# A change to a kernel

A Trainium2 kernel in raw Bass for eight cores. Each change is traced through the code before it is run; then its result is given, and at the end why.

## The inputs

From the reference program:

~~~python
kernel_name = 'mk_seq_preln_d1_jaxref_2048_12f9f8'
def setup_inputs(seed: int = 0):
    np.random.seed(seed)
    _w = jnp.asarray
    def _L0_attn_setup():
        import jax, jax.numpy as jnp
        import numpy as np
        D_MODEL = 2048
        NUM_HEADS = 32
        NUM_KV_HEADS = 8
        HEAD_DIM = D_MODEL // NUM_HEADS
        KV_DIM = NUM_KV_HEADS * HEAD_DIM
        key = jax.random.key(seed)
        ks = jax.random.split(key, 9)
        s = 1.0 / np.sqrt(D_MODEL)
        x = jax.random.normal(ks[0], (4, 1024, D_MODEL), dtype=jnp.float32)
        Wq = jax.random.uniform(ks[1], (D_MODEL, D_MODEL), jnp.float32, -s, s)
        bq = jax.random.uniform(ks[2], (D_MODEL,), jnp.float32, -s, s)
        Wk = jax.random.uniform(ks[3], (D_MODEL, KV_DIM), jnp.float32, -s, s)
        bk = jax.random.uniform(ks[4], (KV_DIM,), jnp.float32, -s, s)
        Wv = jax.random.uniform(ks[5], (D_MODEL, KV_DIM), jnp.float32, -s, s)
        bv = jax.random.uniform(ks[6], (KV_DIM,), jnp.float32, -s, s)
        Wo = jax.random.uniform(ks[7], (D_MODEL, D_MODEL), jnp.float32, -s, s)
        bo = jax.random.uniform(ks[8], (D_MODEL,), jnp.float32, -s, s)
        return {'x': x, 'Wq': Wq, 'bq': bq, 'Wk': Wk, 'bk': bk, 'Wv': Wv, 'bv': bv, 'Wo': Wo, 'bo': bo}
    _L0_attn_in = _L0_attn_setup()
    def _L0_ffn_setup():
        import jax, jax.numpy as jnp
        import numpy as np
        ZERO_POINT = 128.0
        def _dequant(wq, scale):
            return (wq.astype(jnp.float32) - ZERO_POINT) * scale[:, None]
        key = jax.random.key(seed)
        ks = jax.random.split(key, 7)
        H, I = (2048, 8192)
        B, S = (2, 2048)
        hidden_state = jax.random.normal(ks[0], (B, S, H), dtype=jnp.float32)
        gate_w = jax.random.randint(ks[1], (I, H), 0, 256, dtype=jnp.int32)
        up_w = jax.random.randint(ks[2], (I, H), 0, 256, dtype=jnp.int32)
        down_w = jax.random.randint(ks[3], (H, I), 0, 256, dtype=jnp.int32)
        gate_scale = jax.random.uniform(ks[4], (I,), dtype=jnp.float32) * 0.02
        up_scale = jax.random.uniform(ks[5], (I,), dtype=jnp.float32) * 0.02
        down_scale = jax.random.uniform(ks[6], (H,), dtype=jnp.float32) * 0.02
        return {'hidden_state': hidden_state, 'gate_w': gate_w, 'gate_scale': gate_scale, 'up_w': up_w, 'up_scale': up_scale, 'down_w': down_w, 'down_scale': down_scale}
    _L0_ffn_in = _L0_ffn_setup()
    _d = {
        "L0_attn_x": _L0_attn_in["x"],
        "L0_attn_Wq": _L0_attn_in["Wq"],
        "L0_attn_bq": _L0_attn_in["bq"],
        "L0_attn_Wk": _L0_attn_in["Wk"],
        "L0_attn_bk": _L0_attn_in["bk"],
        "L0_attn_Wv": _L0_attn_in["Wv"],
        "L0_attn_bv": _L0_attn_in["bv"],
        "L0_attn_Wo": _L0_attn_in["Wo"],
        "L0_attn_bo": _L0_attn_in["bo"],
        "L0_ffn_gate_w": _L0_ffn_in["gate_w"],
        "L0_ffn_gate_scale": _L0_ffn_in["gate_scale"],
        "L0_ffn_up_w": _L0_ffn_in["up_w"],
        "L0_ffn_up_scale": _L0_ffn_in["up_scale"],
        "L0_ffn_down_w": _L0_ffn_in["down_w"],
        "L0_ffn_down_scale": _L0_ffn_in["down_scale"],
    }
    _x0 = _d["L0_attn_x"]
    _d["L0_attn_x"] = jax.random.normal(jax.random.fold_in(jax.random.key(seed), 1), (4, 2048, 2048), dtype=_x0.dtype)
    del _x0
    return _d
~~~

## The kernel

This version passes the check below. Parts that the changes do not touch are left out, as marked.

~~~python
import numpy as np
import ml_dtypes
import concourse.bass as bass
import concourse.mybir as mybir
from concourse.bass_utils import run_bass_kernel_spmd
from contextlib import ExitStack
F32 = mybir.dt.float32
BF16 = mybir.dt.bfloat16
I32 = mybir.dt.int32
U8 = mybir.dt.uint8
AF = mybir.ActivationFunctionType
ALU = mybir.AluOpType
AX = mybir.AxisListType
P = 128
D = 2048
S = 2048
TOK = 1024
KVD = 512
NH, NKV, HD = 32, 8, 64
II = 8192
EPS = 1e-5
KB = 1024
ARENA_BYTES = 203 * KB
def _pair_of_head(h):
    j2, r = divmod(h, 8)
    if r < 4:
        return 4 * j2 + r, 0
    return 4 * j2 + (r - 4), 64
def _heads_of_pair(pj):
    j2, i = divmod(pj, 4)
    return 8 * j2 + i, 8 * j2 + 4 + i
def build_program():
    nc = bass.Bass("TRN2", target_bir_lowering=False)
    xt = nc.dram_tensor("xt", [S, D], F32, kind="ExternalInput")
    wq = nc.dram_tensor("wq", [16, P, D], F32, kind="ExternalInput")
    wk = nc.dram_tensor("wk", [P, II], F32, kind="ExternalInput")
    wv = nc.dram_tensor("wv", [P, II], F32, kind="ExternalInput")
    wo = nc.dram_tensor("wo", [4, P, II], F32, kind="ExternalInput")
    bq2 = nc.dram_tensor("bq2", [P, 16], F32, kind="ExternalInput")
    bk2 = nc.dram_tensor("bk2", [P, 4], F32, kind="ExternalInput")
    bvb = nc.dram_tensor("bvb", [P, KVD], F32, kind="ExternalInput")
    bob = nc.dram_tensor("bob", [P, D], F32, kind="ExternalInput")
    gwt = nc.dram_tensor("gwt", [32, P, 4096], I32, kind="ExternalInput")
    uwt = nc.dram_tensor("uwt", [32, P, 4096], I32, kind="ExternalInput")
    dwt = nc.dram_tensor("dwt", [4, 8, P, 4096], I32, kind="ExternalInput")
    gs2 = nc.dram_tensor("gs2", [P, 64], F32, kind="ExternalInput")
    us2 = nc.dram_tensor("us2", [P, 64], F32, kind="ExternalInput")
    dsb_d = nc.dram_tensor("dsb", [P, D], F32, kind="ExternalInput")
    ident_d = nc.dram_tensor("ident", [P, P], BF16, kind="ExternalInput")
    out_d = nc.dram_tensor("out", [TOK, D], F32, kind="ExternalOutput")
    x2d = nc.dram_tensor("x2d", [TOK, D], F32, kind="Internal")
    hmd = nc.dram_tensor("hmd", [12, P, D], BF16, kind="Internal")
    with ExitStack() as ctx:
        def sbuf(name, shape, dtype):
            return ctx.enter_context(nc.sbuf_tensor(name, shape, dtype))
        def psum(name, shape, dtype):
            return ctx.enter_context(nc.psum_tensor(name, shape, dtype))
        arena = sbuf("arena", [P, ARENA_BYTES], U8)
        vb = arena.bitcast(BF16)
        vf = arena.bitcast(F32)
        def bfv(off, cols):
            return vb[:, off // 2: off // 2 + cols]
        def f32v(off, cols):
            return vf[:, off // 4: off // 4 + cols]
# ... lines 65 to 73 left out
        PS_A = psum("PS_A", [P, 1024], F32)
        PS_B = psum("PS_B", [P, 1024], F32)
        PS_C = psum("PS_C", [P, 1024], F32)
        PS_D = psum("PS_D", [P, 1024], F32)
        PS_TR = PS_D.bitcast(BF16)
        SEM = {}
        for _s in (["XDC", "XDI", "BOB", "WK", "WV"]
# ... lines 81 to 90 left out
            SEM[_s] = ctx.enter_context(nc.semaphore(_s))
        PE = SEM["PE"]
        ACT = SEM["ACT"]
        DVE = SEM["DVE"]
        GP = SEM["GP"]
        EL = {"t": [], "v": [], "s": [], "y": [], "g": []}
        C = dict(pe=0, act=0, dve=0, gp=0)
        DC = {k: 0 for k in SEM}
        def y_dma(sname, out, in_):
            s = SEM[sname]
            EL["y"].append(lambda e, o=out, i=in_:
                           e.dma_start(o, i).then_inc(s, 16))
            DC[sname] += 16
            return DC[sname]
        def g_dma(sname, out, in_):
            s = SEM[sname]
            EL["g"].append(lambda e, o=out, i=in_:
                           e.dma_start(o, i).then_inc(s, 16))
            DC[sname] += 16
            return DC[sname]
        def _wait(lst, sem, val):
            if val > 0:
                if isinstance(sem, str):
                    sem = SEM[sem]
                lst.append(lambda e, s=sem, v=val: e.wait_ge(s, v))
        def t_wait(sem, val):
            _wait(EL["t"], sem, val)
        def v_wait(sem, val):
            _wait(EL["v"], sem, val)
        def s_wait(sem, val):
            _wait(EL["s"], sem, val)
        def y_wait(sem, val):
            _wait(EL["y"], sem, val)
        def g_wait(sem, val):
            _wait(EL["g"], sem, val)
        def mm(out, l, r, start, stop, inc=False, skip=False):
            if inc:
                C['pe'] += 1
                EL["t"].append(lambda e, o=out, ll=l, rr=r, a=start, b=stop, k=skip:
                               e.matmul(o, ll, rr, start=a, stop=b,
                                        skip_group_check=k).then_inc(PE, 1))
            else:
                EL["t"].append(lambda e, o=out, ll=l, rr=r, a=start, b=stop, k=skip:
                               e.matmul(o, ll, rr, start=a, stop=b,
                                        skip_group_check=k))
            return C['pe']
        def t_trans(out, in_, inc=False):
            if inc:
                C['pe'] += 1
                EL["t"].append(lambda e, o=out, i=in_:
                               e.transpose(o, i, identb[:]).then_inc(PE, 1))
            else:
                EL["t"].append(lambda e, o=out, i=in_:
                               e.transpose(o, i, identb[:]))
            return C['pe']
# ... lines 146 to 158 left out
        def v_op(name, *args, inc=False, chain=False):
            if chain:
                v_wait(DVE, C['dve'])
            if inc:
                C['dve'] += 1
                EL["v"].append(lambda e, n=name, a=args:
                               getattr(e, n)(*a).then_inc(DVE, 1))
            else:
                EL["v"].append(lambda e, n=name, a=args: getattr(e, n)(*a))
            return C['dve']
        def g_op(name, *args):
            C['gp'] += 1
            EL["g"].append(lambda e, n=name, a=args:
                           getattr(e, n)(*a).then_inc(GP, 1))
            return C['gp']
        HT_KB = {0: 82, 1: 0, 2: 66, 3: 130}
        def HT(b, c):
            return bfv((HT_KB[b] + c) * KB, 512)
        def HT_all(b):
            return bfv(HT_KB[b] * KB, 16 * 512).rearrange("p (c n) -> p c n", c=16)
        def KT(j2):
            return bfv((16 + 4 * j2) * KB, 2048)
        def V128(t):
            return bfv((32 + 2 * t) * KB, 1024)
        def CTXT(qh, dc):
            return bfv((66 + 16 * qh + dc) * KB, 512)
        WK = bfv(98 * KB, II)
        WV = bfv(114 * KB, II)
        def WQ(i):
            return bfv((130 + 4 * (i % 4)) * KB, D)
        XT_KB = [146, 154, 170, 178]
        def XT(g):
            return f32v(XT_KB[g % 4] * KB, D)
        def HB(g):
            return bfv((186 + 4 * (g % 3)) * KB, D)
        def PT(n):
            return bfv((146 + 2 * (n % 8)) * KB, 1024)
        def QT(grp, i):
            return bfv((162 + 4 * (grp % 2) + i) * KB, 512)
        def CTU(u):
            return f32v((170 + 4 * (u % 2)) * KB, 1024)
        REC = f32v(178 * KB, 1024)
        BOB = f32v(182 * KB, D)
        def XC(w):
            return f32v((190 + 2 * (w % 4)) * KB, 512)
        def half(ps, i):
            return ps[:, (i % 2) * 512:(i % 2) * 512 + 512]
# ... lines 206 to 210 left out
        ORDER = [8, 9, 10, 11, 12, 13, 14, 15, 0, 1, 2, 3, 4, 5, 6, 7]
        xd_x, dve_mv, act_r, dve_n, pe_tr = {}, {}, {}, {}, {}
        ev0, ev1, pe_v, dve_v1, pe_k, act_k = {}, {}, {}, {}, {}, {}
        xd_consts = [0]
        def ld_x(g):
            y_wait(DVE, dve_n.get(g - 4, 0))
            xd_x[g] = ("XD%d" % (g % 4), y_dma(
                "XD%d" % (g % 4), XT(g), xt[ORDER[g] * P:(ORDER[g] + 1) * P, :]))
            if g == 2:
                y_dma("XDC", bvbb[:], bvb[:])
            if g == 3:
                y_dma("XDC", bk2b[:], bk2[:])
                y_dma("XDC", bq2b[:], bq2[:])
                y_dma("XDC", gs2b[:], gs2[:])
                xd_consts[0] = y_dma("XDC", us2b[:], us2[:])
        def rstd(k):
            s_wait(DVE, dve_mv[k])
            s_act(mv[k % 8][:, 2:3], mv[k % 8][:, 1:2], AF.Ln,
                  bias=epsb[:], inc=True)
            act_r[k] = s_act(mv[k % 8][:, 3:4], mv[k % 8][:, 2:3], AF.Exp,
                             scale=-0.5, inc=True, chain=True)
        def normalise(k, dst, src):
            v_wait(ACT, act_r[k])
            dve_n[k] = v_op("tensor_scalar", dst, src, mv[k % 8][:, 0:1],
                            mv[k % 8][:, 3:4], ALU.subtract, ALU.mult, inc=True)
        def stats1(g):
            v_wait(*xd_x[g])
            for c in range(4):
                v_op("bn_stats", bns[g % 8][:, c * 6:(c + 1) * 6],
                     XT(g)[:, c * 512:(c + 1) * 512], inc=True)
            dve_mv[g] = v_op("bn_aggr", mv[g % 8][:, 0:2], bns[g % 8][:],
                             inc=True, chain=True)
            rstd(g)
        def norm1(g):
            v_wait(PE, pe_tr.get((g - 3, 1), 0))
            normalise(g, HB(g), XT(g))
        def tr1(g):
            if g == 0:
                t_wait("XDI", xd_ident)
            t_wait(DVE, dve_n[g])
            for h in range(2):
                if g:
                    t_wait(*((DVE, ev0[g - 1]), (ACT, ev1[g - 1]))[h])
                for c in range(8):
                    c8 = h * 8 + c
                    t_trans(PS_TR[:, h * 1024 + c * P:h * 1024 + (c + 1) * P],
                            HB(g)[:, c8 * P:(c8 + 1) * P], inc=(c == 7))
                pe_tr[(g, h)] = C['pe']
        def trdst(g, h):
            b, bt = divmod(ORDER[g], 4)
            return (HT_all(b)[:, h * 8:(h + 1) * 8, bt * P:(bt + 1) * P],
                    PS_TR[:, h * 1024:(h + 1) * 1024]
                    .rearrange("p (c n) -> p c n", c=8))
        def trev(g):
            v_wait(PE, pe_tr[(g, 0)])
            ev0[g] = v_op("tensor_copy", *trdst(g, 0), inc=True)
            s_wait(PE, pe_tr[(g, 1)])
            ev1[g] = s_act(*trdst(g, 1), AF.Copy, inc=True)
        def vproj(g):
            b, bt = divmod(ORDER[g], 4)
            if g == 0:
                t_wait("WV", wd_wv)
            t_wait(DVE, max(ev0[g], dve_v1.get(g - 2, 0)))
            t_wait(ACT, ev1[g])
            for c in range(16):
                mm(half(PS_A, g), HT(b, c)[:, bt * P:(bt + 1) * P],
                   WV[:, c * 512:(c + 1) * 512], start=(c == 0), stop=(c == 15),
                   inc=(c == 15))
            pe_v[g] = C['pe']
        def vev(g):
            if g == 0:
                v_wait("XDC", xd_consts[0])
            v_wait(PE, pe_v[g])
            dve_v1[g] = v_op(
                "tensor_add",
                V128(ORDER[g]).rearrange("p (k n) -> p k n", k=8)[:, :, 0:64],
                half(PS_A, g).rearrange("p (k n) -> p k n", k=8),
                bvbb.rearrange("p (k n) -> p k n", k=8), inc=True)
        def kproj(i):
            b, m = ORDER[4 * (i // 4)] // 4, i % 4
            if i == 0:
                t_wait("WK", wd_wk)
                s_wait("XDC", xd_consts[0])
            g = 4 * (i // 4) + 3
            t_wait(DVE, ev0[g])
            t_wait(ACT, max(ev1[g], act_k.get(i - 2, 0)))
            for c in range(16):
                mm(half(PS_B, i), WK[:, c * 512 + m * P:c * 512 + (m + 1) * P],
                   HT(b, c), start=(c == 0), stop=(c == 15), inc=(c == 15))
            pe_k[i] = C['pe']
        def kev(i):
            b, m = ORDER[4 * (i // 4)] // 4, i % 4
            s_wait(PE, pe_k[i])
            act_k[i] = s_act(KT(m)[:, b * 512:(b + 1) * 512], half(PS_B, i),
                             AF.Identity, bias=bk2b[:, m:m + 1], inc=True)
        QLOC = [0, 2, 1, 3]
        wd_wq, pe_q, dve_q = {}, {}, {}
        def qmi(k):
            return 4 * ((k // 4) % 4) + QLOC[k % 4]
        def ld_wq(k):
            wd_wq[k] = ("WQ%d" % (k % 4),
                        g_dma("WQ%d" % (k % 4), WQ(k), wq[qmi(k), :, :]))
        def q_mm(k, c, ps):
            mm(ps, WQ(k)[:, c * P:(c + 1) * P], HT(k // 16, c),
               start=(c == 0), stop=(c == 15), inc=(c == 15))
            pe_q[k] = C['pe']
        def q_ev(k, ps):
            v_wait(PE, pe_q[k])
            for hh in range(2):
                pj, base = _pair_of_head(2 * qmi(k) + hh)
                dve_q[k] = v_op(
                    "tensor_scalar_add", QT(k // 4, pj % 4)[base:base + 64, :],
                    ps[hh * 64:(hh + 1) * 64, :],
                    bq2b[hh * 64:(hh + 1) * 64, qmi(k):qmi(k) + 1], inc=(hh == 1))
# ... lines 325 to 377 left out
        def ld_wo(i, n, kb):
            wd_wo[i] = ("WO%d" % (i % 4), g_dma("WO%d" % (i % 4),
                                                bfv(kb * KB, II), wo[n, :, :]))
        units = [(qh, pj) for qh in range(2) for pj in range(16)]
        act_e, pe_s, pe_x, dve_ct, dve_nm = {}, {}, {}, {}, {}
        XSCHED = {4: [0], 5: [1, 2], 6: [3], 7: [4, 5]}
        for s_ in range(8, 18):
            XSCHED[s_] = [s_ - 2]
        def scores(n):
            u, kc = divmod(n, 16)
            qh, pj = units[u]
            j2, i = divmod(pj, 4)
            grp = u // 4
            ps = (PS_A, PS_B)[n % 2]
            if n == 0:
                t_wait(DVE, dve_0)
                t_wait(ACT, act_0)
            t_wait(ACT, act_e.get(n - 2, 0))
            if kc == 0 and i == 0 and grp:
                t_wait(DVE, dve_q[4 * grp + 3])
            mm(ps[:, 0:512], KT(j2)[0:64, kc * P:(kc + 1) * P],
               QT(grp, i)[0:64, :], start=True, stop=True)
            mm(ps[:, 512:1024], KT(j2)[64:128, kc * P:(kc + 1) * P],
               QT(grp, i)[64:128, :], start=True, stop=True, inc=True)
            pe_s[n] = C['pe']
            if n == 0:
                s_wait(DVE, dve_0)
            s_wait(PE, pe_s[n])
            act_e[n] = s_act(PT(n), ps[:], AF.Exp, scale=0.125, inc=True)
        def context(u, kc):
            j2 = units[u][1] // 4
            n = 16 * u + kc
            if n == 0:
                t_wait(GP, gp_ones)
            t_wait(ACT, act_e[n])
            if kc == 0:
                t_wait(DVE, dve_ct.get(u - 1, 0))
            for hh in range(2):
                mm(PS_C[:, hh * 512:(hh + 1) * 512],
                   V128(kc)[:, (2 * j2 + hh) * P:(2 * j2 + hh + 1) * P],
                   PT(n)[:, hh * 512:(hh + 1) * 512],
                   start=(kc == 0), stop=(kc == 15), inc=(hh == 1))
            pe_x[n] = C['pe']
        def divide(u):
            qh, pj = units[u]
            v_wait(PE, pe_x[16 * u + 15])
            v_wait(DVE, dve_nm.get(u - 2, 0))
            dve_ct[u] = v_op("tensor_copy", CTU(u), PS_C[:], inc=True)
            v_wait(DVE, max(dve_ct[u], dve_nm.get(u - 1, 0)))
            for hh in range(2):
                cs = slice(hh * 512, hh * 512 + 512)
                r = v_op("reciprocal", REC[0:64, cs], CTU(u)[64:128, cs], inc=True)
            for hh, h in enumerate(_heads_of_pair(pj)):
                cs = slice(hh * 512, hh * 512 + 512)
                b = (h % 2) * 64
                if hh == 0:
                    v_wait(DVE, r)
                dve_nm[u] = v_op("tensor_mul", CTXT(qh, h // 2)[b:b + 64, :],
                                 CTU(u)[0:64, cs], REC[0:64, cs], inc=True)
        fill_free = {}
        fill_n = [0]
        xd_xc, gp_xc, xd_x2c, pe_w, dve_w2, dve_bn = {}, {}, {}, {}, {}, {}
        def fill_bank():
            k = fill_n[0]
            fill_n[0] += 1
            if k >= 2:
                t_wait(DVE, fill_free[k - 2])
            return k, half(PS_D, k)
        def q_tile(k):
            f, ps = fill_bank()
            t_wait(*wd_wq[k])
            for c in range(16):
                q_mm(k, c, ps)
                if c == 15:
                    q_ev(k, ps)
                    fill_free[f] = dve_q[k]
                    if k + 4 < 32:
                        g_wait(PE, pe_q[k])
                        ld_wq(k + 4)
                    elif k == 31:
                        g_wait(PE, pe_q[k])
                        ld_wo(4, 0, 0)
                        ld_wo(5, 1, 130)
                yield
        def ld_xc(w):
            if w >= 4:
                y_wait("X2C%d" % (w % 4), xd_x2c[w - 4])
            n, tm = divmod(w, 4)
            xd_xc[w] = ("XC%d" % (w % 4), y_dma(
                "XC%d" % (w % 4), XC(w),
                xt[tm * P:(tm + 1) * P, n * 512:(n + 1) * 512]))
        def bo_xc(w):
            g_wait(*xd_xc[w])
            if w == 0:
                g_wait("BOB", xd_bob)
            n = w // 4
            gp_xc[w] = g_op("tensor_tensor", XC(w), XC(w),
                            BOB[:, n * 512:(n + 1) * 512], ALU.add)
        WO_KB = {0: 98, 1: 114, 2: 98, 3: 114}
        def w_tile(w):
            n, tm = divmod(w, 4)
            f, ps = fill_bank()
            bo_xc(w)
            t_wait(*wd_wo[n])
            t_wait(DVE, dve_nm[15])
            for dc in range(16):
                mm(ps, CTXT(0, dc)[:, tm * P:(tm + 1) * P],
                   bfv(WO_KB[n] * KB, II)[:, dc * 512:(dc + 1) * 512],
                   start=(dc == 0), stop=(dc == 15), inc=(dc == 15))
                if dc == 15:
                    pe_w[w] = C['pe']
                    v_wait(PE, pe_w[w])
                    v_wait(GP, gp_xc[w])
                    dve_w2[w] = v_op("tensor_tensor", XC(w), ps, XC(w), ALU.add,
                                     inc=True)
                    fill_free[f] = dve_w2[w]
                    v_wait(DVE, dve_w2[w])
                    dve_bn[w] = v_op("bn_stats", bns[tm][:, n * 6:(n + 1) * 6],
                                     XC(w), inc=True)
                    y_wait(DVE, dve_bn[w])
                    xd_x2c[w] = y_dma(
                        "X2C%d" % tm, x2d[tm * P:(tm + 1) * P,
                                          n * 512:(n + 1) * 512], XC(w))
                    if w + 4 < 16:
                        ld_xc(w + 4)
                    if w in (3, 7):
                        g_wait(PE, pe_w[w])
                        ld_wo(2 + w // 4, 2 + w // 4, WO_KB[2 + w // 4])
                yield
        def filler():
            for k in range(4, 20):
                yield from q_tile(k)
            k, w = 20, 0
            for pat in ("QQWQQWW", "QWQWQWQ", "QWQWQWQ", "WWWWWWW"):
                for c in pat:
                    if c == "Q":
                        yield from q_tile(k)
                        k += 1
                    else:
                        yield from w_tile(w)
                        w += 1
        F0 = [1, 1, 3, 2, 1, 0, 1, 0, 1, 1, 1, 1, 1, 1, 1, 0]
        F1 = [2, 1, 4, 4, 2, 0, 2, 0, 2, 2, 1, 2, 2, 1, 2, 1]
        FU0 = [0] * 8 + [2] * 8
        g_wait(PE, pe_0)
        ld_wo(0, 0, 98)
        ld_wo(1, 1, 114)
        fill = filler()
        for n in range(514):
            u, s = divmod(n, 16)
            if n < 512:
                scores(n)
            for uu, ss in ((u - 1, s + 16), (u, s)):
                if 0 <= uu < 32:
                    for kc in XSCHED.get(ss, ()):
                        context(uu, kc)
                        if kc == 15:
                            divide(uu)
            if n < 512:
                for _ in range((FU0 if u == 0 else F0 if u < 16 else F1)[s]):
                    next(fill)
            if n == 16 * 16:
                y_wait(PE, pe_0)
                for w in range(4):
                    ld_xc(w)
        for _ in fill:
            raise AssertionError
        def blk(kb, cols=512):
            return bfv(kb * KB, cols)
        SEQ = [0, 1, 4, 2, 5, 3, 6, 7]
        XR_KB = {0: 16, 1: 24, 4: 32, 2: 40, 5: 170, 3: 16, 6: 24, 7: 16}
        XR_PREV = {3: 0, 6: 1, 7: 3}
        def XR(tm):
            return f32v(XR_KB[tm] * KB, D)
        def HB2(tm):
            return bfv((198, 146)[SEQ.index(tm) % 2] * KB, D)
        XS_KB = {4: 32, 3: 40, 6: 48, 7: 56, 1: 150}
        def XS(j):
            return bfv(XS_KB[j] * KB, 4096)
        RAW_KB = [190, 98, 106, 114]
        def RAW(i):
            return bfv(RAW_KB[i % 4] * KB, 4096)
        SUM_KB = [158, 122]
        SUM_IDX = {5: 0, 1: 1, 2: 2, 7: 3, 6: 4}
        def SUM(i, j):
            return bfv((SUM_KB[i % 2] + 2 * SUM_IDX[j]) * KB, 1024)
        def WT(s):
            return f32v((132 + 4 * s) * KB, 512)
        def VT(s):
            return f32v((134 + 4 * s) * KB, 512)
        GS_IDX = {11: 0, 12: 1, 21: 2, 22: 3}
        def GSL(j):
            return bfv((140 + GS_IDX[j]) * KB, 512)
        PSALL = [PS_A, PS_B, PS_C, PS_D]
        def BK(i):
            return PSALL[i // 2][:, (i % 2) * 512:(i % 2) * 512 + 512]
        H2_KB = {(0, 0): 66, (1, 0): 74, (0, 1): 82, (1, 1): 90}
        def B_(hh, th):
            return bfv(H2_KB[(hh, th)] * KB, 4096).rearrange("p (c n) -> p c n", c=8)
        def xsv(j):
            return XS(j).rearrange("p (c n) -> p c n", c=8)
        hm_free = ([0 + 4 * i for i in range(8)] + [170 + 4 * i for i in range(5)])
        hm_home = {}
        for p_ in range(12):
            hm_home[p_] = [hm_free[p_] + b for b in range(4)]
        later = ([kb + b for kb in hm_free for b in range(4)]
                 + list(range(144, 150)) + [64, 65] + list(range(198, 203))
                 + list(range(74, 90)))
        late_first = later[48:] + later[:48]
        for p_ in range(12, 32):
            hm_home[p_] = late_first[4 * (p_ - 12):4 * (p_ - 12) + 4]
        reload_kb = [32 + 4 * i for i in range(8)] + [150 + 4 * i for i in range(4)]
        def HM(p, isub, th):
            return blk(hm_home[p][isub * 2 + th])
        raw_dma, pe_m, act_cen, dve_sum = {}, {}, {}, {}
        def load_raw(i):
            if i < 64:
                src = (gwt if i % 2 == 0 else uwt)[i // 2, :, :]
            else:
                src = dwt[(i - 64) // 8, DGRP[(i - 64) % 8], :, :]
            raw_dma[i] = ("RW%d" % (i % 4), g_dma("RW%d" % (i % 4), RAW(i), src))
        DGRP = [3, 4, 5, 6, 7, 0, 1, 2]
        def center(i, q):
            if q == 0:
                s_wait(*raw_dma[i])
            v = RAW(i)[:, q * 1024:(q + 1) * 1024]
            act_cen[i] = s_act(v, v, AF.Copy, bias=-128.0, inc=True)
        SUMS = {5: (0, 1, "add"), 1: (0, 3, "add"), 2: (2, 3, "add"),
                7: (1, 3, "subtract"), 6: (2, 0, "subtract")}
        def wsum(i, j):
            qa, qb, op = SUMS[j]
            v_wait(ACT, act_cen[i])
            v_wait(PE, pe_m.get((i - 2, j), 0))
            r = RAW(i)
            dve_sum[(i, j)] = v_op(
                "tensor_tensor", SUM(i, j), r[:, qa * 1024:(qa + 1) * 1024],
                r[:, qb * 1024:(qb + 1) * 1024], ALU_OF[op], inc=True)
        ALU_OF = {"add": ALU.add, "subtract": ALU.subtract}
        xd_xr, pe_wo, dve_x2, gp_xr, xd_x2o = {}, {}, {}, {}, {}
        pe_t2, act_t2, dve_xs = {}, {}, {}
        PS3 = [PS_A, PS_B, PS_C]
        WO2 = [bfv(kb * KB, II) for kb in (0, 130, 98, 114)]
        XRS = {16: 0, 24: 1, 32: 2, 40: 3, 170: 4}
        def n2(tm):
            return 16 + tm
        def ld_xr(tm):
            s = XRS[XR_KB[tm]]
            if tm == 0:
                y_wait(PE, pe_s[447])
            if tm == 1:
                y_wait(PE, pe_s[511])
            if tm in (4, 2):
                y_wait(PE, pe_x[511])
            if tm == 5:
                y_wait(DVE, dve_nm[31])
            if tm in XR_PREV:
                y_wait(DVE, dve_n[n2(XR_PREV[tm])])
            if tm < 4:
                y_wait("X2C%d" % tm, xd_x2c[12 + tm])
                src = x2d
            else:
                src = xt
            xd_xr[tm] = ("XR%d" % s, y_dma("XR%d" % s, XR(tm),
                                           src[tm * P:(tm + 1) * P, :]))
            if tm >= 4:
                g_wait(*xd_xr[tm])
                gp_xr[tm] = g_op("tensor_tensor", XR(tm), XR(tm), BOB, ALU.add)
        def wo_mm(tm, h, dcs):
            for dc in dcs:
                if tm == 4 and h == 0:
                    t_wait(DVE, dve_nm[31 if dc in (13, 15) else 30])
                for n in range(2):
                    mm(PS3[(2 * (tm - 4) + h) % 3][:, n * 512:n * 512 + 512],
                       CTXT(1, dc)[:, (tm - 4) * P:(tm - 3) * P],
                       WO2[2 * h + n][:, dc * 512:(dc + 1) * 512],
                       start=(dc == 0), stop=(dc == 15), inc=(dc == 15 and n == 1))
            pe_wo[(tm, h)] = C['pe']
        DC4 = [d for d in range(16) if d not in (13, 15)]
        def wo_tile(tm):
            if tm == 4:
                t_wait(ACT, act_e[511])
                t_wait(*wd_wo[4])
                t_wait(*wd_wo[5])
                wo_mm(4, 0, DC4)
                t_wait(*wd_wo[3])
                wo_mm(4, 1, DC4)
                wo_mm(4, 0, (13, 15))
                wo_mm(4, 1, (13, 15))
                return
            for h in range(2):
                idx = 2 * (tm - 4) + h
                t_wait(DVE, dve_ct[31] if idx == 2 else
                       dve_x2[(4 + (idx - 3) // 2, (idx - 3) % 2)])
                wo_mm(tm, h, range(16))
        def x2_tile(tm):
            for h in range(2):
                ps = PS3[(2 * (tm - 4) + h) % 3]
                v_wait(PE, pe_wo[(tm, h)])
                v_wait(GP, gp_xr[tm])
                sl = slice(h * 1024, h * 1024 + 1024)
                dve_x2[(tm, h)] = v_op("tensor_tensor", XR(tm)[:, sl], ps[:],
                                       XR(tm)[:, sl], ALU.add, inc=True)
                v_wait(DVE, dve_x2[(tm, h)])
                for c in (2 * h, 2 * h + 1):
                    bn = v_op("bn_stats", bns[tm][:, c * 6:(c + 1) * 6],
                              XR(tm)[:, c * 512:(c + 1) * 512], inc=True)
            y_wait(DVE, dve_x2[(tm, 1)])
            s = XRS[XR_KB[tm]]
            xd_x2o[tm] = y_dma("X2O%d" % s, x2d[tm * P:(tm + 1) * P, :], XR(tm))
            return bn
        def aggr2(tm, bn):
            v_wait(DVE, bn)
            dve_mv[n2(tm)] = v_op("bn_aggr", mv[tm][:, 0:2], bns[tm][:], inc=True)
            rstd(n2(tm))
        def norm2(tm):
            i = SEQ.index(tm)
            if tm < 4:
                v_wait(*xd_xr[tm])
            if i >= 2:
                v_wait(PE, pe_t2[(SEQ[i - 2], 1)])
            normalise(n2(tm), HB2(tm), XR(tm))
        def tr2(tm):
            i = SEQ.index(tm)
            t_wait(DVE, dve_n[n2(tm)])
            for h in range(2):
                if i:
                    t_wait(ACT, act_t2[(SEQ[i - 1], h)])
                else:
                    t_wait(DVE, max(fill_free.values()))
                for c in range(8):
                    c8 = h * 8 + c
                    t_trans(PS_TR[:, h * 1024 + c * P:h * 1024 + (c + 1) * P],
                            HB2(tm)[:, c8 * P:(c8 + 1) * P], inc=(c == 7))
                pe_t2[(tm, h)] = C['pe']
                s_wait(PE, pe_t2[(tm, h)])
                act_t2[(tm, h)] = s_act(
                    B_(h, tm // 4)[:, :, (tm % 4) * P:(tm % 4 + 1) * P],
                    PS_TR[:, h * 1024:(h + 1) * 1024]
                    .rearrange("p (c n) -> p c n", c=8), AF.Copy, inc=True)
        def xs_cols(tm):
            c = slice((tm - 4) * P, (tm - 3) * P)
            v_wait(ACT, act_t2[(tm, 1)] if tm < 7 else ev7["s"])
            for j, x, y, op in ((1, B_(0, 0), B_(1, 1), ALU.add),
                                (3, B_(0, 1), B_(1, 1), ALU.subtract),
                                (7, B_(1, 0), B_(1, 1), ALU.add),
                                (6, B_(0, 0), B_(0, 1), ALU.add)):
                dve_xs[j] = v_op("tensor_tensor", xsv(j)[:, :, c],
                                 x[:, :, c], y[:, :, c], op, inc=True)
        def tile7():
            for c in range(4):
                ps = PS3[(6 + c // 2) % 3][:, (c % 2) * 512:(c % 2) * 512 + 512]
                if c % 2 == 0:
                    t_wait(DVE, dve_x2[(5, 1) if c == 0 else (6, 0)])
                for dc in range(16):
                    mm(ps, CTXT(1, dc)[:, 384:512],
                       WO2[c][:, dc * 512:(dc + 1) * 512],
                       start=(dc == 0), stop=(dc == 15), inc=(dc == 15))
                v_wait(PE, C['pe'])
                v_wait(GP, gp_xr[7])
                v = XR(7)[:, c * 512:(c + 1) * 512]
                x2 = v_op("tensor_tensor", v, ps, v, ALU.add, inc=True)
                v_wait(DVE, x2)
                bn = v_op("bn_stats", bns[7][:, c * 6:(c + 1) * 6], v, inc=True)
                if c == 1:
                    fill_gap()
            pe_wo[(7, 1)] = C['pe']
            dve_x2[(7, 1)] = x2
            aggr2(7, bn)
            y_wait(DVE, x2)
            s_ = XRS[XR_KB[7]]
            xd_x2o[7] = y_dma("X2O%d" % s_, x2d[7 * P:8 * P, :], XR(7))
        def fill_gap():
            xs_cols(5)
            v_wait(ACT, act_t2[(3, 1)])
            dve_xs[4] = v_op("tensor_tensor", xsv(4), B_(1, 0), B_(0, 0),
                             ALU.subtract, inc=True)
        def norm7():
            v_wait(ACT, act_r[n2(7)])
            v_wait(PE, pe_t2[(6 - 1, 1)])
            n = {}
            for h in (1, 0):
                sl = slice(h * 1024, h * 1024 + 1024)
                n[h] = v_op("tensor_scalar", HB2(7)[:, sl], XR(7)[:, sl],
                            mv[7][:, 0:1], mv[7][:, 3:4], ALU.subtract, ALU.mult,
                            inc=True)
            for h in (1, 0):
                t_wait(DVE, n[h])
                t_wait(ACT, act_t2[(6, h)])
                for c in range(8):
                    c8 = h * 8 + c
                    t_trans(PS_TR[:, h * 1024 + c * P:h * 1024 + (c + 1) * P],
                            HB2(7)[:, c8 * P:(c8 + 1) * P], inc=(c == 7))
                pe_t2[(7, h)] = C['pe']
                dst = B_(h, 1)[:, :, 384:512]
                src = PS_TR[:, h * 1024:(h + 1) * 1024] \
                    .rearrange("p (c n) -> p c n", c=8)
                if h == 1:
                    v_wait(PE, pe_t2[(7, h)])
                    ev7["v"] = v_op("tensor_copy", dst, src, inc=True)
                else:
                    s_wait(PE, pe_t2[(7, h)])
                    ev7["s"] = s_act(dst, src, AF.Copy, inc=True)
        ev7 = {}
        for tm in (0, 1, 4, 2, 5):
            ld_xr(tm)
        for tm in range(4):
            aggr2(tm, dve_bn[12 + tm])
        norm2(0)
        ld_xr(3)
        norm2(1)
        ld_xr(6)
        wo_tile(4)
        tr2(0)
        tr2(1)
        for i in range(4):
            g_wait("X2C%d" % i, xd_x2c[12 + i])
        g_wait(PE, pe_wo[(4, 1)])
        load_raw(0)
        aggr2(4, x2_tile(4))
        norm2(2)
        norm2(4)
        wo_tile(5)
        tr2(4)
        tr2(2)
        aggr2(5, x2_tile(5))
        norm2(3)
        ld_xr(7)
        norm2(5)
        xs_cols(4)
        wo_tile(6)
        tr2(5)
        tr2(3)
        aggr2(6, x2_tile(6))
        norm2(6)
        for q in range(4):
            center(0, q)
        tile7()
        tr2(6)
        g_wait(PE, pe_wo[(7, 1)])
        for i in range(1, 4):
            load_raw(i)
        t_wait(ACT, act_cen[0])
        t_wait(DVE, max(dve_xs[4], dve_x2[(6, 1)]))
        B11 = [blk(66 + c) for c in range(8)]
        B22 = [blk(90 + c) for c in range(8)]
        def xop(j):
            if j == 2:
                return B11
            if j == 5:
                return B22
            return [XS(j)[:, c * 512:(c + 1) * 512] for c in range(8)]
        def wop(u, j):
            if j == 3:
                src = RAW(u)[:, 0:1024]
            elif j == 4:
                src = RAW(u)[:, 3072:4096]
            else:
                src = SUM(u, j)
            return [src[:, c * P:(c + 1) * P] for c in range(8)]
        xops = {j: xop(j) for j in range(1, 8)}
        act_s5, act_g, dve_w, dve_v, dve_v2 = {}, {}, {}, {}, {}
        dve_t11, dve_t22, dve_hm = {}, {}, {}
        xd_hsp, xd_hrl = {}, {}
        def product(u, j, bank, first, last):
            w = wop(u, j)
            for c in range(8):
                mm(BK(bank), w[c], xops[j][c], start=(first and c == 0),
                   stop=(c == 7), inc=(c == 7), skip=not first)
            pe_m[(u, j)] = C['pe']
        def gu_unit(u):
            p, up = divmod(u, 2)
            ba, bd, be = 3 * up, 3 * up + 1, 3 * up + 2
            W, V = WT(up), VT(up)
            def sums(j):
                if u + 1 < 64:
                    wsum(u + 1, j)
            def cen(q):
                center(u + 2, q)
            def hmid(pos, isub, th, src, ready):
                v_wait(ACT, act_g[(p, pos)])
                if pos == 12 and p == 0:
                    for tm in (4, 5, 6, 7):
                        v_wait("X2O%d" % XRS[XR_KB[tm]], xd_x2o[tm])
                    v_wait(GP, gp_xr[7])
                if pos == 12 and p in hm_war:
                    v_wait("HSP", hm_war[p])
                dve_hm[(p, pos)] = v_op(
                    "scalar_tensor_tensor", HM(p, isub, th), src,
                    us2b[:, 2 * p + isub:2 * p + isub + 1], GSL(pos),
                    ALU.mult, ALU.mult, inc=True)
            def gate(pos, isub, src):
                if p > 0:
                    s_wait(DVE, dve_hm[(p - 1, pos)])
                act_g[(p, pos)] = s_act(
                    GSL(pos), src, AF.Silu,
                    scale=gs2b[:, 2 * p + isub:2 * p + isub + 1], inc=True)
            if u == 0:
                product(0, 4, bd, True, False)
                norm7()
                xs_cols(6)
                v_wait(DVE, ev7["v"])
                xs_cols(7)
                for j in (5, 1, 2, 7, 6):
                    wsum(0, j)
                t_wait(DVE, ev7["v"])
            t_wait(DVE, max(dve_sum[(u, 5)], dve_t22.get(u - 2, 0)))
            product(u, 5, be, True, False)
            s_wait(PE, pe_m[(u, 5)])
            if u >= 2:
                if up:
                    s_wait(DVE, dve_hm[(p - 1, 11)])
                else:
                    s_wait(DVE, dve_t11[u - 2])
            act_s5[u] = s_act(W, BK(be), AF.Copy, inc=True)
            if u == 0:
                for q in range(4):
                    center(1, q)
            t_wait(ACT, act_cen[u])
            t_wait(DVE, dve_v2.get(u - 2, 0))
            if u:
                product(u, 4, bd, True, False)
            v_wait(ACT, act_s5[u])
            v_wait(PE, pe_m[(u, 4)])
            dve_w[u] = v_op("tensor_tensor", W, BK(bd), W, ALU.subtract, inc=True)
            sums(5)
            cen(0)
            cen(1)
            t_wait(DVE, max(dve_sum[(u, 1)], dve_t11.get(u - 2, 0), dve_xs[1]))
            product(u, 1, ba, True, False)
            v_wait(PE, pe_m[(u, 1)])
            v_wait(DVE, dve_w[u])
            if u >= 2 and not up:
                v_wait(ACT, act_g[(p - 1, 22)])
            dve_v[u] = v_op("tensor_tensor", V, BK(ba), W, ALU.add, inc=True)
            sums(1)
            t_wait(ACT, act_s5[u])
            product(u, 3, be, False, False)
            if up:
                v_wait(PE, pe_m[(u, 3)])
                hmid(12, 0, 1, BK(be), None)
            else:
                s_wait(PE, pe_m[(u, 3)])
                gate(12, 0, BK(be))
            sums(2)
            cen(2)
            t_wait(DVE, max(dve_w[u], dve_sum[(u, 2)]))
            product(u, 2, bd, False, True)
            if up:
                v_wait(PE, pe_m[(u, 2)])
                hmid(21, 1, 0, BK(bd), None)
            else:
                s_wait(PE, pe_m[(u, 2)])
                gate(21, 1, BK(bd))
                v_wait(ACT, act_g[(p, 21)])
            v_wait(DVE, dve_v[u])
            dve_v2[u] = v_op("tensor_tensor", V, V, BK(bd), ALU.subtract, inc=True)
            sums(7)
            cen(3)
            t_wait(DVE, max(dve_v[u], dve_sum[(u, 7)]))
            product(u, 7, ba, False, True)
            v_wait(PE, pe_m[(u, 7)])
            dve_t11[u] = v_op("tensor_tensor", W, BK(ba), W, ALU.add, inc=True)
            sums(6)
            if up:
                v_wait(DVE, dve_t11[u])
                hmid(11, 0, 0, W, None)
            else:
                s_wait(DVE, dve_t11[u])
                gate(11, 0, W)
            t_wait(DVE, dve_sum[(u, 6)])
            if up:
                t_wait(DVE, dve_hm[(p, 12)])
            else:
                t_wait(ACT, act_g[(p, 12)])
            product(u, 6, be, False, True)
            v_wait(PE, pe_m[(u, 6)])
            v_wait(DVE, dve_v2[u])
            dve_t22[u] = v_op("tensor_tensor", V, V, BK(be), ALU.add, inc=True)
            if up:
                v_wait(DVE, dve_t22[u])
                hmid(22, 1, 1, V, None)
            else:
                s_wait(DVE, dve_t22[u])
                gate(22, 1, V)
            if u + 4 < 96:
                g_wait(PE, pe_m[(u, 3)])
                g_wait(DVE, dve_sum[(u, 6)])
                load_raw(u + 4)
            if up and p < 12:
                y_wait(DVE, dve_hm[(p, 22)])
                y_wait(DVE, dve_hm[(p, 11)])
                xd_hsp[p] = y_dma("HSP", hmd[p, :, :], blk(hm_home[p][0], 2048))
        hm_war = {}
        for p in range(32):
            if p == 12:
                for p_ in range(12, 32):
                    hm_war[p_] = xd_hsp[11]
            gu_unit(2 * p)
            gu_unit(2 * p + 1)
        DSBv = f32v(122 * KB, D)
        y_wait(PE, pe_m[(63, 6)])
        xd_dsb = y_dma("DSB", DSBv, dsb_d[:])
        y_wait("HSP", xd_hsp[11])
        for p in range(12):
            xd_hrl[p // 4] = y_dma("HRL%d" % (p // 4), blk(reload_kb[p], 2048),
                                   hmd[p, :, :])
            hm_home[p] = [reload_kb[p] + b for b in range(4)]
        def X2P(tm):
            return f32v(((66 if tm < 4 else 82) + 2 * tm) * KB, 512)
        def TD(i):
            return f32v((132 + 2 * (i % 2)) * KB, 512)
        xd_xp, xd_op, dve_ev, pe_dn = {}, {}, {}, {}
        def ld_x2(q, tm):
            if q == 0:
                if tm == 0:
                    y_wait(PE, pe_m[(63, 2)])
            else:
                y_wait("OP%d" % tm, xd_op[(q - 1, tm)])
            xd_xp[(q, tm)] = y_dma(
                "XP%d" % tm, X2P(tm),
                x2d[tm * P:(tm + 1) * P, q * 512:(q + 1) * 512])
        for tm in range(8):
            ld_x2(0, tm)
        for c in range(32):
            q, cc = divmod(c, 8)
            grp = DGRP[cc]
            i = 64 + c
            t_wait(ACT, act_cen[i])
            if q == 0 and cc >= 5:
                t_wait("HRL%d" % (cc - 5), xd_hrl[cc - 5])
            if q == 0 and cc < 5:
                t_wait(DVE, dve_hm[(4 * grp + 3, 22)])
            for tm in range(8):
                if cc == 0:
                    if q == 0:
                        t_wait(DVE, dve_t22[62 if tm < 3 else 63])
                    else:
                        t_wait(DVE, dve_ev[(q - 1, tm)])
                for k in range(8):
                    pr, isub = 4 * grp + k // 2, k % 2
                    mm(BK(tm), HM(pr, isub, tm // 4)[:, (tm % 4) * P:
                                                     (tm % 4 + 1) * P],
                       RAW(i)[:, k * 512:(k + 1) * 512],
                       start=(cc == 0 and k == 0), stop=(cc == 7 and k == 7),
                       inc=(k == 7))
                if cc == 7:
                    v_wait(PE, C['pe'])
                    if q == 0 and tm == 0:
                        v_wait("DSB", xd_dsb)
                    n = 8 * q + tm
                    v_op("tensor_tensor", TD(n), BK(tm),
                         DSBv[:, q * 512:(q + 1) * 512], ALU.mult, inc=True)
                    v_wait("XP%d" % tm, xd_xp[(q, tm)])
                    v = X2P(tm)
                    dve_ev[(q, tm)] = v_op(
                        "tensor_tensor", v, v, TD(n), ALU.add,
                        inc=True, chain=True)
                    y_wait(DVE, dve_ev[(q, tm)])
                    xd_op[(q, tm)] = y_dma(
                        "OP%d" % tm,
                        out_d[tm * P:(tm + 1) * P, q * 512:(q + 1) * 512], v)
            pe_dn[c] = C['pe']
            if c + 4 < 32:
                g_wait(PE, pe_dn[c])
                load_raw(i + 4)
            if c + 2 < 32:
                for k in range(4):
                    center(i + 2, k)
            if cc == 7 and q < 3:
                for tm in range(8):
                    ld_x2(q + 1, tm)
        for tm in range(8):
            y_wait("OP%d" % tm, xd_op[(3, tm)])
        return _finish(nc, EL)
def _finish(nc, EL):
    with nc.Block() as block:
        @block.tensor
        def _(eng):
            for f in EL["t"]:
                f(eng)
        @block.vector
        def _(eng):
            for f in EL["v"]:
                f(eng)
        @block.scalar
        def _(eng):
            for f in EL["s"]:
                f(eng)
        @block.sync
        def _(eng):
            for f in EL["y"]:
                f(eng)
        @block.gpsimd
        def _(eng):
            for f in EL["g"]:
                f(eng)
    return nc
_cache = {}
def _get_program():
    if "p" not in _cache:
        _cache["p"] = build_program()
    return _cache["p"]
# ... lines 1080 to 1127 left out
def kernel(**inputs):
    nc = _get_program()
    in_maps = make_in_maps(inputs)
    res = run_bass_kernel_spmd(nc, in_maps, core_ids=list(range(8)))
    out = np.empty((4, S, D), np.float32)
    for c in range(8):
        b, half = divmod(c, 2)
        out[b, half * TOK:(half + 1) * TOK] = res.results[c]["out"]
    return out
~~~

## The check

Each version is built for the chip and then run in the instruction-level simulator with its race detector on. The run must end, and the outputs must be finite and agree with the reference within bounds. A version can fail by a data race, a semaphore race, a deadlock, NaN or inf, wrong values, a read of memory that it has not written, or a refusal by the build. The simulator fills memory that was never written with NaN and refuses most reads of bytes that still belong to an earlier tile.

## Change 1, to the kernel above

~~~diff
--- before.py
+++ after.py
@@ -545,7 +545,7 @@
         def blk(kb, cols=512):
             return bfv(kb * KB, cols)
         SEQ = [0, 1, 4, 2, 5, 3, 6, 7]
-        XR_KB = {0: 16, 1: 24, 4: 32, 2: 40, 5: 170, 3: 16, 6: 24, 7: 16}
+        XR_KB = {0: 16, 1: 24, 4: 56, 2: 40, 5: 170, 3: 16, 6: 24, 7: 16}
         XR_PREV = {3: 0, 6: 1, 7: 3}
         def XR(tm):
             return f32v(XR_KB[tm] * KB, D)
@@ -617,7 +617,7 @@
         pe_t2, act_t2, dve_xs = {}, {}, {}
         PS3 = [PS_A, PS_B, PS_C]
         WO2 = [bfv(kb * KB, II) for kb in (0, 130, 98, 114)]
-        XRS = {16: 0, 24: 1, 32: 2, 40: 3, 170: 4}
+        XRS = {16: 0, 24: 1, 56: 2, 40: 3, 170: 4}
         def n2(tm):
             return 16 + tm
         def ld_xr(tm):
@@ -717,6 +717,9 @@
         def xs_cols(tm):
             c = slice((tm - 4) * P, (tm - 3) * P)
             v_wait(ACT, act_t2[(tm, 1)] if tm < 7 else ev7["s"])
+            if tm == 4:
+                v_wait(DVE, dve_n[n2(4)])
+                v_wait("X2O2", xd_x2o[4])
             for j, x, y, op in ((1, B_(0, 0), B_(1, 1), ALU.add),
                                 (3, B_(0, 1), B_(1, 1), ALU.subtract),
                                 (7, B_(1, 0), B_(1, 1), ALU.add),
@@ -739,17 +742,23 @@
                 v_wait(DVE, x2)
                 bn = v_op("bn_stats", bns[7][:, c * 6:(c + 1) * 6], v, inc=True)
                 if c == 1:
-                    fill_gap()
+                    xs4_cols(3)
+                    wsum(0, 5)
+                    tr2(6)
+                if c == 2:
+                    xs_cols(6)
             pe_wo[(7, 1)] = C['pe']
             dve_x2[(7, 1)] = x2
             aggr2(7, bn)
+            wsum(0, 1)
             y_wait(DVE, x2)
             s_ = XRS[XR_KB[7]]
             xd_x2o[7] = y_dma("X2O%d" % s_, x2d[7 * P:8 * P, :], XR(7))
-        def fill_gap():
-            xs_cols(5)
-            v_wait(ACT, act_t2[(3, 1)])
-            dve_xs[4] = v_op("tensor_tensor", xsv(4), B_(1, 0), B_(0, 0),
+        def xs4_cols(tm):
+            c = slice(tm * P, (tm + 1) * P)
+            v_wait(ACT, act_t2[(tm, 1)])
+            dve_xs[4] = v_op("tensor_tensor", xsv(4)[:, :, c],
+                             B_(1, 0)[:, :, c], B_(0, 0)[:, :, c],
                              ALU.subtract, inc=True)
         def norm7():
             v_wait(ACT, act_r[n2(7)])
@@ -796,6 +805,8 @@
         aggr2(4, x2_tile(4))
         norm2(2)
         norm2(4)
+        xs4_cols(0)
+        xs4_cols(1)
         wo_tile(5)
         tr2(4)
         tr2(2)
@@ -804,15 +815,16 @@
         ld_xr(7)
         norm2(5)
         xs_cols(4)
+        xs4_cols(2)
         wo_tile(6)
         tr2(5)
         tr2(3)
         aggr2(6, x2_tile(6))
+        xs_cols(5)
         norm2(6)
         for q in range(4):
             center(0, q)
         tile7()
-        tr2(6)
         g_wait(PE, pe_wo[(7, 1)])
         for i in range(1, 4):
             load_raw(i)
@@ -874,10 +886,9 @@
             if u == 0:
                 product(0, 4, bd, True, False)
                 norm7()
-                xs_cols(6)
                 v_wait(DVE, ev7["v"])
                 xs_cols(7)
-                for j in (5, 1, 2, 7, 6):
+                for j in (2, 7, 6):
                     wsum(0, j)
                 t_wait(DVE, ev7["v"])
             t_wait(DVE, max(dve_sum[(u, 5)], dve_t22.get(u - 2, 0)))
~~~

### Trace

1. The diff, in order.
- `XR_KB[4]` goes from 32 to 56, and the `XRS` key from 32 to 56. XR(4) moves to bytes 56-64 KB, and its semaphores stay XR2 and X2O2.
- `xs_cols(4)` gains DVE waits on `dve_n[n2(4)]` and X2O2.
- `tile7`: after c==1 it runs `xs4_cols(3)`, `wsum(0, 5)`, `tr2(6)`; after c==2, `xs_cols(6)`; after `aggr2(7)`, `wsum(0, 1)`.
- `fill_gap` becomes `xs4_cols(tm)`, which writes one 128-column slice of XS(4).
- The main sequence gains `xs4_cols(0)`, `(1)`, `(2)` and `xs_cols(5)`, and loses `tr2(6)` after `tile7`.
- `gu_unit(0)` loses `xs_cols(6)` and the sums for j=5 and j=1.

2. XR(4) at 56-64 KB. The earlier owner is V128(12..15), at 32+2t KB. `ld_xr(4)` keeps `y_wait(PE, pe_x[511])`, the last context matmul, so the load is ordered. XR(2) at 40-48 and XR(5) at 170-178 do not meet it. The next owner is XS(7) at 56 KB, first written by `xs_cols(4)`. The readers of XR(4) are `norm2(4)` and the store to x2d. The new lines wait for both: `v_wait(DVE, dve_n[n2(4)])` and `v_wait("X2O2", xd_x2o[4])`. Only tm=4 uses slot 2, so that value is 16, one full DMA increment. The GP add is ordered earlier by `v_wait(GP, gp_xr[4])` in `x2_tile(4)`. Closed.

3. Can the X2O2 wait deadlock? On the sync queue the store follows the loads of tiles 3 and 6 (waits on `dve_n` of tiles 0 and 1) and `y_wait(DVE, dve_x2[(4, 1)])`. All of those DVE ops precede `xs_cols(4)`. No cycle.

4. XS(4) at 32-40 KB is now written early by `xs4_cols(0)` and `(1)`. The old bytes are V128(0..3). DVE has already passed `v_wait(PE, pe_wo[(4, h)])`, which lies after `pe_x[511]` in the PE count. Nothing loads XR at 32 KB any more. The sources, B_(0,0) and B_(1,0) columns 0:128 and 128:256, come from `tr2(0)` and `tr2(1)`, and `v_wait(ACT, act_t2[(tm, 1)])` covers both halves. `xs4_cols(2)` follows `tr2(2)`, and `xs4_cols(3)` follows `tr2(3)`. All four slices are written before the final `dve_xs[4]`.

5. `xs_cols(5)` after `x2_tile(6)`: `tr2(5)` has been emitted, and column 1 of B_(0,0) and B_(1,0) came from `tr2(1)`. Its destinations lie in XS regions whose first slice `xs_cols(4)` already wrote. Closed.

6. `tr2(6)` inside `tile7`. It evicts into B_(h,1) columns 256:384, over CTXT(1,·) columns 256:384, which `wo_tile(6)` has finished reading. `tile7` reads columns 384:512, which are disjoint. Its DVE wait is for `norm2(6)`, emitted before `tile7`; its ACT waits are for the evictions of tile 3. PS_TR is PS_D, while `tile7` accumulates in PS_A (c=0,1) and PS_B (c=2,3), so no bank is shared. `xs_cols(6)` after c==2 waits on ACT evictions whose PE work is placed before c==2. No cycle.

7. `wsum(0, 5)` waits on `act_cen[0]`, set before `tile7`. Those centres wait on RW0, and `load_raw(0)` needs only `pe_wo[(4,1)]` and X2C, so no later DVE work is involved. SUM(0,5) is 158-160 KB and SUM(0,1) 160-162 KB, old PT space last read at `pe_x[511]`. XS(1) ends at 158 KB. Closed.

8. Banks at unit 0: ba=0, bd=1, be=2. `product(0, 4)` starts bank 1 after `t_wait(DVE, max(dve_xs[4], dve_x2[(6, 1)]))`. `dve_xs[4]` now comes from `xs4_cols(3)`, after the c=1 add that drains bank 1. `product(0, 5)` waits for `ev7["v"]`, after the bank 2 drain. `norm7` overwrites HB2(3) at 146 KB; DVE has waited on `act_t2[(3, 1)]`, which follows its transposes.

9. The moved sums lower two thresholds. Before the change, `wsum(0, 5)` and `wsum(0, 1)` came after `xs_cols(7)`, so a PE wait on `dve_sum[(0, 1)]` covered all four writes of `xs_cols(7)`. Now both values belong to `tile7`. Is every XS operand still ordered?
- DVE order at unit 0: norm7's ops and `ev7["v"]`, then `xs_cols(7)` with j=1, 3, 7, 6, then sums 2, 7, 6. Let `ev7["v"]` be E. Then `dve_xs[1]`=E+1, `dve_xs[3]`=E+2, `dve_xs[7]`=E+3, `dve_xs[6]`=E+4, and sums 2, 7, 6 are E+5 to E+7.
- PE, product 5: waits for E and reads B22, filled by `ev7["v"]`. Ordered.
- PE, product 1: `max(dve_sum[(0, 1)], 0, dve_xs[1])` = E+1. Reads XS(1). Ordered.
- PE, product 3: its only new wait is `t_wait(ACT, act_s5[0])`. It reads XS(3), all 512 columns of each chunk. Columns 384:512 are written at E+2.

10. Does `act_s5[0]` carry E+2? On ACT it is preceded by `s_wait(PE, pe_m[(0, 5)])`; the DVE waits there sit under `if u >= 2`. Product 5 itself required only E. The body of `s_act` is partly left out, but this call passes no `chain`, and the printed calls put their DVE waits in separate `s_wait` lines. The ACT work ahead of it, `ev7["s"]`, waits on PE transposes, which need no DVE op later than norm7's. `t_wait(ACT, act_cen[0])` concerns RAW(0). `dve_v2.get(-2, 0)` is 0 and adds nothing.

11. Could DVE's E+1 imply E+2? No; E+2 is the next DVE instruction and has its own increment. Its write to XS(3) columns 384:512 (within 40-48 KB) is ordered with no PE read in product 3. Product 1's eight matmuls probably give DVE enough time in practice, but no semaphore expresses that order. The Trainium skill says that the engines run independently and synchronise only through semaphores. The finding stands: a read after write on XS(3) that nothing orders.

12. The remaining products: product 2 waits `max(dve_w[0], dve_sum[(0, 2)])`, at least E+5, which covers XS(7) and XS(6) for products 7 and 6. B11 columns 384:512 for product 2 come from `tr2(3)` on ACT and are long ordered. Later units are past all these counts.

13. Weighing. The relocation of XR(4), the XS(4) slices and the early `tr2(6)` all close. One fault remains: in unit 0, product 3 reads XS(3) under a wait reaching only `dve_xs[1]`, while `dve_xs[3]` is one increment later. The order is missing on every schedule, although the values would probably be right by timing. The forecast is a data race between the Vector write and the Tensor read of XS(3).

Verdict before the run: it fails with a data race (chance of passing: 8 in 100).

### Result

The version failed with a data race.

~~~text
RaceCondition: Single-core race (core 0)
READ(arena) without proper synchronization with prior op WRITE(arena) which is DVE instruction #449, but this READ is only synchronized with DVE instructions through #448.
Prior Instruction I-12450 : DVE TensorTensor out=[dt.bfloat16@arena_set+20864:[[103936, 128], [512, 8], [1, 128]]] in=[dt.bfloat16@arena_set+42368:[[103936, 128], [512, 8], [1, 128]], dt.bfloat16@arena_set+46464:[[103936, 128], [512, 8], [1, 128]]] op=AluOpType.subtract  update:S[DVE]++1
Current Instruction I-5380 :  PE Matmult out=[dt.float32@PS_B_set:[[1024, 128], [1, 512]]] in=[dt.bfloat16@arena_set+20480:[[103936, 128], [1, 512]], dt.bfloat16@arena_set+97280:[[103936, 128], [1, 128]]] start_tensor_calc=False stop_tensor_calc=False tile_size=(128, 128) tile_position=(0, 0) 
~~~

## Trying a fix

Steps 9 to 11 found this fault. DVE #449 is the `dve_xs[3]` subtract into XS(3) columns 384:512 (element 20864, 41728 bytes); #448 is `dve_xs[1]`. The PE read at element 20480, 40 KB, is unit 0's `product(u, 3, ...)`, lacking a wait for #449.

~~~diff
--- before.py
+++ after.py
@@ -923,4 +923,6 @@
             sums(1)
             t_wait(ACT, act_s5[u])
+            if u == 0:
+                t_wait(DVE, dve_xs[3])
             product(u, 3, be, False, False)
             if up:
~~~

At unit 0 `dve_xs[3]` holds the count from `xs_cols(7)`, so product 3 now follows the last write of XS(3). That DVE work needs only transposes placed earlier on PE, so no cycle arises. Products 7 and 6 read XS(7) and XS(6) after the wait for `dve_w[0]`, which follows both writes. No count or byte changes. The remaining risk is a second fault in the moved work of `tile7` that this race hid. Chance of passing: 88 in 100.

The patched version passed the check.

The run confirms that the added wait clears the reported race and uncovers no second fault; the patched version was not run on a chip. The patch cures the fault, adds no excess order and gives up no part of the change. The forecast's "needs only transposes placed earlier on PE" is false: the in-order DVE queue also needs `tile7`'s matmuls, by `v_wait(PE, C['pe'])`. These too precede product 3, so no cycle arises.

## Why change 1 failed

The rule is in the Trainium skill's architecture overview: engines synchronise only through semaphores, and unsynchronised access to one memory is a real hazard. Before the change, product 3 needed no wait of its own, because product 5 had already waited on `dve_sum[(0, 5)]`, then issued after all of `xs_cols(7)`. A chip could read stale columns, or timing could hide the race; no chip run shows which.

The trace in hindsight. The forecast was right and reached the real cause. Step 9 decided it by placing `dve_xs[1]` and `dve_xs[3]` one increment apart, and steps 10 and 11 ruled out cover through `act_s5[0]`. The result is consistent with step 10's reading of the partly left-out `s_act`. Step 11's "probably give DVE enough time in practice" is a guess that no run settles. Step 2's list of the readers of XR(4) is incomplete: the adds and `bn_stats` of `x2_tile(4)` also read it, but they have lower Vector counts than `norm2(4)`, so the wait on `dve_n[n2(4)]` covers them. Step 7's "needs only" is too narrow: `load_raw(0)` also stands behind the Pool queue's waits for the loads of XR(4), XR(5) and XR(6), which need Vector work such as `norm2(1)`; all of that is earlier than `tile7`, so its conclusion holds. The patched version keeps the moved XR(4), the XS(4) slices and the early `tr2(6)`, and its pass agrees with steps 2 to 8 as far as the simulator checks.

To carry over. When a change moves an operation whose semaphore count other engines wait on to an earlier place, recompute which writes each such wait still covers, including for later readers that have no wait of their own.
